# A change to a kernel

A Trainium2 kernel in raw Bass. Each change is traced through the code before it is run; then its result is given, and at the end why.

## The inputs

From the reference program:

~~~python
kernel_name = 'mk_adaln_ffn_d4_seqx_r8_6ba9fa'
~~~

The reference program's inputs, by name, type and shape:

~~~text
x: float32 [64, 32, 128]
cond_8: float32 [64, 8]
L0_cond_weight: float32 [8, 128, 128]
L0_cond_mask: float32 [128, 128]
L0_cond_bias: float32 [128]
L0_ffn_Wg: float32 [8, 128]
L0_ffn_ln_scale: float32 [8, 128]
L0_ffn_ln_bias: float32 [8, 128]
L0_ffn_W1: float32 [8, 128, 32]
L0_ffn_b1: float32 [8, 32]
L0_ffn_W2: float32 [8, 32, 128]
L0_ffn_b2: float32 [8, 128]
L1_cond_skill_gate: float32 [8, 128, 512]
L1_cond_skill_up: float32 [8, 128, 512]
L1_cond_skill_down: float32 [8, 512, 128]
L1_cond_shared_gate: float32 [128, 512]
L1_cond_shared_up: float32 [128, 512]
L1_cond_shared_down: float32 [512, 128]
L1_ffn_gate_w: float32 [128, 32]
L1_ffn_shared_gate_w: float32 [128, 256]
L1_ffn_shared_up_w: float32 [128, 256]
L1_ffn_shared_down_w: float32 [256, 128]
L1_ffn_routed_gate_w: float32 [32, 128, 256]
L1_ffn_routed_up_w: float32 [32, 128, 256]
L1_ffn_routed_down_w: float32 [32, 256, 128]
L2_cond_W_base: float32 [128, 128]
L2_cond_b_base: float32 [128]
L2_cond_As: float32 [8, 16, 128]
L2_cond_Bs: float32 [8, 128, 16]
L2_ffn_weight: float32 [128, 128]
L2_ffn_ln_gamma: float32 [128]
L2_ffn_ln_beta: float32 [128]
L3_cond_W_up: float32 [8, 256, 128]
L3_cond_b_up: float32 [8, 256]
L3_cond_W_gate: float32 [8, 256, 128]
L3_cond_b_gate: float32 [8, 256]
L3_cond_W_down: float32 [8, 128, 256]
L3_cond_b_down: float32 [8, 128]
L3_ffn_k0: bool [256, 512]
L3_ffn_k1: bool [512, 512]
L3_ffn_k2: bool [512, 128]
L3_ffn_s0: float32 []
L3_ffn_s1: float32 []
L3_ffn_s2: float32 []
~~~

## The kernel

This version passes the check below. Parts that the changes do not touch are left out, as marked.

~~~python
from contextlib import ExitStack
import numpy as np
import concourse.bass as bass
from concourse import mybir
F32 = mybir.dt.float32
F32R = mybir.dt.float32r
BF16 = mybir.dt.bfloat16
I32 = mybir.dt.int32
U8 = mybir.dt.uint8
ALU = mybir.AluOpType
ACT = mybir.ActivationFunctionType
AX_X = mybir.AxisListType.X
P = 128
NSEQ, SEQ = 64, 32
NTOK = NSEQ * SEQ
NT = NTOK // P
SPT = P // SEQ
CH = 512
NC = NTOK // CH
TPC = CH // P
E = 8
H0 = 32
I1 = 512
EF, IF = 32, 256
# ... lines 25 to 27 left out
def worst_groups(rows, experts, size):
    return (rows + experts * (size - 1)) // size
G1 = worst_groups(2 * NSEQ, E, SPT)
GF = worst_groups(NTOK, EF, P)
# ... lines 32 to 38 left out
RING = 6
MAGIC = 1.5 * 2.0 ** 23
def f32_constants():
    p = np.arange(P)[:, None]
    q = np.arange(P)[None, :]
    return {
# ... lines 45 to 49 left out
        "place": np.tile(np.arange(SPT * G1)[None, :], (P, 1)),
        "group": np.tile(np.arange(max(G1, GF, G3))[None, :], (P, 1)),
        "steps_seq": np.tile(SPT * np.arange(NSEQ // SPT)[None, :], (P, 1)),
        "rev": np.tile(EF - np.arange(EF)[None, :], (P, 1)),
# ... lines 54 to 58 left out
        "inner": np.tile((np.arange(EF * NT)[None, :] % NT != 0), (P, 1)),
    }
def bf16_constants():
    p = np.arange(P)[:, None]
    q = np.arange(P)[None, :]
    return {
        "ident": (p == q),
        "before": (p < q),
        "ones": np.ones((P, P)),
        "quad": np.concatenate([(q // SEQ == r) & (p >= 0) for r in range(SPT)], 1),
        "pair": np.concatenate([p * (q // SEQ == r) for r in range(SPT)], 1),
        "spread": np.repeat(np.arange(E)[None, :] == p, H0, 1),
    }
def packed(parts, dtype):
    at, where = 0, {}
    for name, a in parts.items():
        where[name] = (at, a.shape[1])
        at += a.shape[1]
    return np.ascontiguousarray(np.concatenate([np.asarray(a, np.float32) for a in parts.values()], 1)).astype(dtype), where
def constants():
    return packed(f32_constants(), np.float32), packed(bf16_constants(), mybir.dt.np(BF16))
class Lane:
    def __init__(self, sem):
        self.sem, self.count, self.todo, self.passed = sem, 0, [], {}
    def do(self, make, *waits):
        self.wait(*waits)
        self.count += 1
        self.todo.append(lambda e: make(e).then_inc(self.sem, 1))
        return (self.sem, self.count)
    def go(self, make, *waits):
        self.wait(*waits)
        self.todo.append(make)
    def wait(self, *waits):
        for w in waits:
            if w is None:
                continue
            if isinstance(w, list):
                self.wait(*w)
                continue
            sem, value = w
            if self.passed.get(id(sem), 0) < value:
                self.passed[id(sem)] = value
                self.todo.append(lambda e, sem=sem, value=value: e.wait_ge(sem, value))
    def last(self):
        return (self.sem, self.count) if self.count else None
    def play(self, e):
        for make in self.todo:
            make(e)
class Arrivals:
    def __init__(self, sem):
        self.sem, self.count = sem, 0
    def dma(self, lane, make, *waits):
        lane.wait(*waits)
        self.count += 16
        lane.todo.append(lambda e: make(e).then_inc(self.sem, 16))
        return (self.sem, self.count)
def bc(ap, n):
    return ap.unsqueeze(2).broadcast_to([ap.shape[0], ap.shape[1], n])
def bm(ap, m):
    return ap.unsqueeze(1).broadcast_to([ap.shape[0], m, ap.shape[1]])
def split(ap, m):
    return ap.rearrange("p (m n) -> p m n", m=m)
def tiles_of(ap):
    return ap.rearrange("(t p) d -> p t d", p=P)
def run(steps):
    last = None
    for last in steps:
        pass
    return last
def last_of(steps):
    last = None
    for last in steps:
        yield
    return last
def interleave(chains, first):
    chains, now = list(zip(chains, first)), 0
    while chains:
        chains = [(c, at) for c, at in chains if now < at or next(c, run) is not run]
        now += 1
class Core:
    pass
def start(nc, ctx, A, out, where32, where16):
    core = Core()
    core.nc, core.ctx, core.A, core.out = nc, ctx, A, out
    core.where32, core.where16 = where32, where16
    core.pe, core.act, core.dve, core.pool, core.sp = (
        Lane(semaphore(core, "done_" + n)) for n in ("pe", "act", "dve", "pool", "sp"))
    core.arrivals = {}
    memory(core)
    return core
def semaphore(core, name):
    return core.ctx.enter_context(core.nc.semaphore(name))
def arrival(core, name):
    if name not in core.arrivals:
        core.arrivals[name] = Arrivals(semaphore(core, "moved_" + name))
    return core.arrivals[name]
def move(core, lane, name, to, of, *waits):
    return arrival(core, name).dma(lane, lambda e: e.dma_start(to, of), *waits)
def gather(core, name, to, of, index, *waits):
    at = bass.IndirectOffsetOnAxis(index, 0)
    return arrival(core, name).dma(core.pool, lambda e: e.indirect_dma_start(to, None, of, at), *waits)
def scatter(core, name, to, index, of, *waits):
    at = bass.IndirectOffsetOnAxis(index, 0)
    return arrival(core, name).dma(core.pool, lambda e: e.indirect_dma_start(to, at, of, None), *waits)
def memory(core):
# ... lines 164 to 166 left out
    core.ctx.enter_context(nc.sbuf_tensor("arena", [P, (nc.sbuf_bytes_remaining - 128) // 4], F32))
    size_of = {F32: 4, F32R: 4, BF16: 2, I32: 4, U8: 1}
    top = [base]
    def put(name, shape, dt=F32, at=top):
        tensor = nc.alloc_sbuf_tensor_at(name, shape, dt, offset=at[0])
        at[0] += -(-int(np.prod(shape[1:])) * size_of[dt] // 32) * 32
        return tensor
    core.cst = put("cst", [P, sum(n for _, n in core.where32.values())])
    core.csb = put("csb", [P, sum(n for _, n in core.where16.values())], BF16)
    core.x_tok = put("x_tok", [P, NT, P])
    core.mix = put("mix", [P, NT, P])
    core.xT = put("xT", [P, NTOK])
    core.small = put("small", [P, 1376])
    core.ints = put("ints", [P, 3 * G1 + 2 * G3 + 2 * NT + GF], I32)
    core.hotb1 = put("hotb1", [P, E], BF16)
    core.hotb3 = put("hotb3", [P, E], BF16)
    core.at1 = put("at1", [P, SPT * G1], BF16)
    core.at3 = put("at3", [P, SPT * G3], BF16)
    core.rows = put("rows", [P, RING, P])
    core.rowsT = put("rowsT", [P, 3, P])
    core.gated = put("gated", [P, 2, I1])
    core.hid = put("hid", [P, 2, I1])
    core.hidT = put("hidT", [P, 2, I1])
    core.compared = put("compared", [P, NT * EF])
    core.hotF = put("hotF", [P, NT * EF], BF16)
    at = [top[0]]
    core.counts, core.running = put("counts", [P, NT * EF], at=at), put("running", [P, NT * EF], at=at)
    core.chosen = put("chosen", [P, 2, 2, CH])
    assert at[0] <= top[0] - 2 * CH * 4
    core.result = put("result", [P, 3, P])
    feed = top[0]
    core.w1f = put("w1f", [P, (EF + 1) * W1F])
    core.late = -(-(top[0] + (E + 1) * W1C * 4 - end) // (W1F * 4))
    mixture = top[0] - core.late * W1F * 4
    top = [mixture]
    core.w1c = put("w1c", [P, (E + 1) * W1C], at=top)
    assert top[0] <= end and core.late > 0
    at = [feed]
    core.l0w = put("l0w", [P, (E + 1) * P], at=at)
    core.maskT = core.l0w[:, E * P:]
    core.cond_all = put("cond_all", [P, E * NSEQ], at=at)
    core.scaled = put("scaled", [P, 2, E, CH], at=at)
    core.l0p = put("l0p", [P, L0P], at=at)
    core.w10, core.w20 = core.l0p[:, 0:E * H0], split(core.l0p[:, E * H0:E * H0 + 2 * P], 2)
    core.lnsT, core.wg0, core.b10, core.l0b = (core.l0p[:, L0P - b:L0P - a] for a, b in (
        (E + 3, 3 * E + 3), (3, E + 3), (1, 3), (0, 1)))
    core.b10s = put("b10s", [P, 2], at=at)
    core.w10s = put("w10s", [P, E * H0], at=at)
    core.w10b = put("w10b", [P, E * H0], at=at)
    core.b20 = put("b20", [E, 3 * P], at=at)
    core.b20p = put("b20p", [E, 3 * P], BF16, at=at)
    core.oh0 = put("oh0", [P, NT * E], BF16, at=at)
    core.ohT = put("ohT", [E, NTOK], BF16, at=at)
    core.h0 = put("h0", [P, 2, 2, CH], at=at)
    core.yT = put("yT", [P, NTOK], at=at)
    core.xhat = put("xhat", [P, NT, P], at=at)
    assert at[0] <= mixture, (at[0], mixture)
    core.bhi = put("bhi", [P, 2, 4 * CH], F32R, at=[mixture])
    core.blo = put("blo", [P, 2, 4 * CH], F32R, at=[mixture + 8 * CH * 4])
    at = [mixture + core.late * W1F * 4]
    core.w3c = put("w3c", [P, E * W3C], at=at)
    core.bias3 = put("bias3", [3, E * W3C], BF16, at=at)
    core.adaT = put("adaT", [P, P], at=at)
    core.wbT = put("wbT", [P, P], at=at)
    core.adbT = put("adbT", [P, P], at=at)
    core.bb2 = put("bb2", [P, P], at=at)
    core.lng2 = put("lng2", [P, 2], at=at)
    core.wraw = put("wraw", [P, P], at=at)
    core.s3 = put("s3", [P, 3], at=at)
    assert at[0] <= end, (at[0], end)
    at = [feed]
    core.wq = put("wq", [P, P], at=at)
    core.b3 = put("b3", [E, B3C], at=at)
    core.b3rest = put("b3rest", [E, 2 * B3C], at=at)
    core.b3p = put("b3p", [E, 3 * B3C], BF16, at=at)
    core.hsT = put("hsT", [P, NC, CH], at=at)
    core.kraw = put("kraw", [P, 2 * F3 + 4 * F3 + 4 * P], U8, at=at)
    core.w3a = put("w3a", [P, F3], F32R, at=at)
    core.w3b = put("w3b", [P, 4 * F3], F32R, at=at)
    core.w3d = put("w3d", [P, 4 * P], F32R, at=at)
    core.uhi = put("uhi", [P, 2, CH], F32R, at=at)
    core.ulo = put("ulo", [P, 2, CH], F32R, at=at)
    core.kf = put("kf", [P, 2 * F3], at=[at[0]])
    core.ahi = put("ahi", [P, 2, 4 * CH], F32R, at=at)
    core.alo = put("alo", [P, 2, 4 * CH], F32R, at=at)
    assert at[0] <= mixture, (at[0], mixture)
    core.bank = [core.ctx.enter_context(nc.psum_tensor(f"bank{i}", [P, CH], F32)) for i in range(8)]
    core.freed = [None] * 8
    core.small_at = core.ints_at = 0
    core.rows_free, core.rowsT_free, core.result_sent = [None] * RING, [None] * 3, [None] * 3
    core.gated_free, core.hid_free, core.hidT_free = [None] * 2, [None] * 2, [None] * 2
    def dram(name, n):
        return nc.dram_tensor(name, [n, P], F32).ap()
    core.x1_rows = dram("x1_rows", NTOK)
    core.mix1_rows = dram("mix1_rows", SPILL1 + P * G1)
    core.sorted_rows = dram("sorted_rows", P * GF)
    core.ffn1_rows = dram("ffn1_rows", P * GF)
    core.x3_rows = dram("x3_rows", NTOK)
    core.mix3_rows = dram("mix3_rows", P * G3)
def c32(core, name, rows=P):
    at, n = core.where32[name]
    return core.cst[0:rows, at:at + n]
def c16(core, name, rows=P):
    at, n = core.where16[name]
    return core.csb[0:rows, at:at + n]
def some(core, n):
    core.small_at += n
    assert core.small_at <= core.small.shape[1], core.small_at
    return core.small[:, core.small_at - n:core.small_at]
def some_ints(core, n):
    core.ints_at += n
    assert core.ints_at <= core.ints.shape[1], core.ints_at
    return core.ints[:, core.ints_at - n:core.ints_at]
def first_loads(core):
    A, sp, act = core.A, core.sp, core.act
    core.got_maps = move(core, act, "l0w", core.l0w[:, :], A["l0w"])
    core.got_xT = [move(core, sp if c % 2 == 0 else act, f"xT_{c}", core.xT[:, c * CH:(c + 1) * CH], A["xT"][:, c * CH:(c + 1) * CH])
                   for c in range(1)]
    core.got_cond_all = move(core, sp, "cond_all", core.cond_all[:, :], A["cond_all"].partition_broadcast(P))
    core.cond2 = some(core, E)
    core.got_cond = [move(core, sp, "cond_a", core.cond2[0:NSEQ, :], A["cond"]),
                     move(core, sp, "cond_b", core.cond2[NSEQ:P, :], A["cond"])]
    core.got0 = move(core, act, "l0p", core.l0p[:, :], A["l0p"])
    core.got_xT += [move(core, sp if c % 2 == 0 else act, f"xT_{c}", core.xT[:, c * CH:(c + 1) * CH], A["xT"][:, c * CH:(c + 1) * CH])
                    for c in range(1, NC)]
    core.got_b20 = move(core, act, "b20", core.b20[:, 0:P], A["b20"])
    core.got_csb = move(core, act, "csb", core.csb[:, :], A["csb"])
    core.got_cst = move(core, sp, "cst", core.cst[:, :], A["cst"])
    core.condT, core.gate_w = some(core, NSEQ), some(core, EF)
    core.got_kept = [move(core, act, "kept", to, of) for to, of in (
        (core.condT[0:E, :], A["condT"]), (core.gate_w, A["gate_w"]))][-1]
    core.got_x = move(core, sp, "x_tok", core.x_tok[:, :, :], tiles_of(A["x"]))
    core.got_w1c = {}
    for e in range(E + 1):
        core.got_w1c[e] = move(core, sp, f"w1c_{e}", core.w1c[:, e * W1C:(e + 1) * W1C], A["w1c"][e])
    core.halves = some(core, NT)
    core.have_halves = core.pool.do(lambda e: e.memset(core.halves, -0.5))
    zero = core.pool.do(lambda e: e.memset(core.rows[:, 0, :], 0.0))
    core.zeroed = move(core, sp, "zeroed", tiles_of(core.sorted_rows), bm(core.rows[:, 0, :], GF), zero)
    core.rows_free[0] = core.zeroed
# ... lines 307 to 330 left out
def bf16_parts(core, x, parts, rest, *waits):
    dve, n = core.dve, x.shape[-1]
    s = dve.do(lambda e: e.tensor_copy(parts[:, 0:n], x), *waits)
    s = dve.do(lambda e: e.tensor_tensor(rest[:, 0:n], x, parts[:, 0:n], ALU.subtract), s)
    s = dve.do(lambda e: e.tensor_copy(parts[:, n:2 * n], rest[:, 0:n]), s)
    s = dve.do(lambda e: e.tensor_tensor(rest[:, n:2 * n], rest[:, 0:n], parts[:, n:2 * n], ALU.subtract), s)
    return dve.do(lambda e: e.tensor_copy(parts[:, 2 * n:3 * n], rest[:, n:2 * n]), s)
def products(core, make, n, *waits):
    core.pe.wait(*waits)
    for i in range(n - 1):
        core.pe.go(lambda e, i=i: make(e, i))
    return core.pe.do(lambda e: make(e, n - 1))
def transposes(core, k, of, *waits):
    return products(core, lambda e, t: e.transpose(core.bank[k][:, t * P:(t + 1) * P], of(t), c32(core, "ident")),
                    TPC, *waits)
# ... lines 346 to 373 left out
    core.wpair, core.hpair, core.hfirst = some(core, 1), some(core, E), some(core, E)
# ... lines 375 to 379 left out
    core.have_pairs = dve.do(lambda e: e.tensor_scalar(core.hfirst, hot1, first, None, ALU.mult))
def route(core, hot, hotb, at, groups, columns, weights, absent):
# ... lines 382 to 385 left out
    m = products(core, lambda e, i: e.matmul(b[:, i * E:(i + 1) * E], c16(core, ("before", "ones")[i]), hotb[:, :],
                                              start=True, stop=True), 2, s, core.got_csb, core.freed[k])
    n = core.where32["steps_seq"][1]
    below = core.chosen[:, 0, 0, 0:E * n]
    ngroups, upto, place = some(core, E), some(core, E), some(core, 1)
    start, pos = some(core, E), some(core, E)
    s = dve.do(lambda e: e.tensor_tensor(split(below, E), bc(b[:, E:2 * E], n), bm(c32(core, "steps_seq"), E), ALU.is_gt), m)
    s = dve.do(lambda e: e.tensor_reduce(ngroups, split(below, E), AX_X, ALU.add), s)
    s = dve.do(lambda e: e.tensor_tensor_scan(upto, c32(core, "ones")[:, 0:E], ngroups, 0.0, ALU.mult, ALU.add), s)
    s = dve.do(lambda e: e.tensor_tensor(start, upto, ngroups, ALU.subtract), s)
    s = core.freed[k] = dve.do(lambda e: e.scalar_tensor_tensor(pos, start, float(SPT), b[:, 0:E], ALU.mult, ALU.add), s)
    yield
    s = dve.do(lambda e: e.tensor_tensor(pos, pos, hot, ALU.mult), s)
    s = dve.do(lambda e: e.tensor_reduce(place, pos, AX_X, ALU.add), s)
    if absent:
        s = dve.do(lambda e: e.tensor_tensor(place, place, c32(core, "absent"), ALU.add), s)
    have_place = s
    yield
    s = dve.do(lambda e: e.tensor_scalar(at[:, :], c32(core, "place")[:, 0:SPT * groups], place, None, ALU.is_equal), s)
    at4 = at[:, :].rearrange("p (g r) -> p r g", r=SPT)
    m = products(core, lambda e, i: e.matmul(
        b[:, 64 * (i // SPT):64 * (i // SPT) + groups],
        c16(core, ("pair", "quad")[i // SPT])[:, i % SPT * P:(i % SPT + 1) * P], at4[:, i % SPT, :],
        start=i % SPT == 0, stop=i % SPT == SPT - 1), 2 * SPT, s, core.freed[k])
    pair, filled, high = some(core, groups), some(core, groups), some(core, groups)
    src, first = some_ints(core, groups), some_ints(core, groups)
    s = dve.do(lambda e: e.tensor_copy(pair, b[:, 0:groups]), m)
    f = core.freed[k] = dve.do(lambda e: e.tensor_copy(filled, b[:, 64:64 + groups]))
    s = dve.do(lambda e: e.tensor_scalar(high, pair, float(NSEQ), -float(NSEQ), ALU.is_ge, ALU.mult), s)
    s = dve.do(lambda e: e.tensor_tensor(high, high, pair, ALU.add), s)
    have_src = dve.do(lambda e: e.tensor_scalar(src, high, float(SEQ), c32(core, "within"), ALU.mult, ALU.add), s)
    dst = scale = have_dst = None
    yield
    if weights is not None:
        dst, scale = some_ints(core, groups), some(core, groups)
        spill = c32(core, "spill")
        s = dve.do(lambda e: e.tensor_scalar(pair, pair, float(SEQ), c32(core, "within"), ALU.mult, ALU.add), have_src)
        s = dve.do(lambda e: e.tensor_tensor(pair, pair, spill, ALU.subtract), s)
        s = dve.do(lambda e: e.tensor_tensor(pair, pair, filled, ALU.mult), s, f)
        have_dst = dve.do(lambda e: e.tensor_tensor(dst, pair, spill, ALU.add), s)
        yield
        wquad, atf = core.chosen[:, 1, 0, :], core.chosen[:, 1, 1, 0:SPT * groups]
        dve.do(lambda e: e.tensor_scalar(wquad, c32(core, "quad"), weights, None, ALU.mult))
        s = dve.do(lambda e: e.tensor_copy(atf, at[:, :]))
        yield
        f4 = atf.rearrange("p (g r) -> p r g", r=SPT)
        m = products(core, lambda e, r: e.matmul(b[:, 0:groups], wquad[:, r * P:(r + 1) * P], f4[:, r, :],
                                                  start=r == 0, stop=r == SPT - 1), SPT, s, core.freed[k])
        core.freed[k] = dve.do(lambda e: e.tensor_copy(scale, b[:, 0:groups]), m)
        have_dst = [have_dst, core.freed[k]]
        yield
    past, expert = core.chosen[:, 0, 1, 0:groups * E], some(core, groups)
    s = dve.do(lambda e: e.tensor_tensor(split(past, groups), bm(upto, groups), bc(c32(core, "group")[:, 0:groups], E), ALU.is_le),
               have_place)
    s = dve.do(lambda e: e.tensor_reduce(expert, split(past, groups), AX_X, ALU.add), s)
    s = dve.do(lambda e: e.tensor_scalar(expert, expert, float(E - 1), float(columns), ALU.min, ALU.mult), s)
    s = dve.do(lambda e: e.tensor_copy(first, expert), s)
    return dict(src=src, dst=dst, scale=scale, first=first, place=place, have_src=have_src,
                have_dst=have_dst, have_first=s, have_place=have_place)
def route_mixtures(core):
    yield from choose(core)
    core.route1 = yield from route(core, core.hpair, core.hotb1, core.at1, G1, W1C, core.wpair, False)
    core.route3 = yield from route(core, core.hfirst, core.hotb3, core.at3, G3, W3C, None, True)
    wplace = core.chosen[:, 0, 0, :]
    s = core.dve.do(lambda e: e.tensor_scalar(wplace, c32(core, "quad"), core.route3["place"], None, ALU.mult),
                    core.route3["have_place"], core.pe.last())
    yield
    m = products(core, lambda e, r: e.matmul(core.bank[7][:, 0:NT], wplace[:, r * P:(r + 1) * P],
                                              c32(core, "pick")[:, r * NT:(r + 1) * NT], start=r == 0, stop=r == SPT - 1),
                     SPT, s, core.freed[7])
    core.back3 = some_ints(core, NT)
    core.have_back3 = core.freed[7] = core.dve.do(lambda e: e.tensor_scalar(
        core.back3, core.bank[7][:, 0:NT], float(SEQ), c32(core, "within"), ALU.mult, ALU.add), m)
    core.routed = core.have_back3
def layer0(core, routing, following):
    pe, act, dve, pool = core.pe, core.act, core.dve, core.pool
    yT, bank, freed = core.yT, core.bank, core.freed
    ident, nseq = c32(core, "ident"), CH // SEQ
    scaled_free, h0_free, gated_free = [None] * 2, [None] * 2, core.gated_free
    stats, best = some(core, 6 * NT), some(core, NT)
    spread = core.where16["spread"][0]
    core.have_x1 = [None] * NC
    ready = {}
    def first_matrices():
        have_w10s = pool.do(lambda e: e.tensor_tensor(split(core.w10s[:, :], E), split(core.w10, E), bc(core.lnsT[:, 0:E], H0), ALU.mult), core.got0)
        s = pool.do(lambda e: e.tensor_tensor(split(core.w10b[:, :], E), split(core.w10, E), bc(core.lnsT[:, E:2 * E], H0), ALU.mult))
        m = products(core, lambda e, h: e.matmul(bank[6][:, h:h + 1], core.w10b[:, h * P:(h + 1) * P], c32(core, "ones")[:, 0:1],
                                                 start=True, stop=True), 2, s, core.got_cst, freed[6])
        freed[6] = dve.do(lambda e: e.tensor_tensor(core.b10s[:, :], core.b10, bank[6][:, 0:2], ALU.add), m, core.got0)
        ready["first"] = [have_w10s, freed[6]]
        ready["b20"] = bf16_parts(core, core.b20[:, 0:P], core.b20p, core.b20[:, P:3 * P], core.got_b20)
    have_yT = []
    have_scaled = {}
    def scalings():
        for c in range(NC):
            for g in range(E):
                if c == 0:
                    w = core.l0w[:, g * P:(g + 1) * P]
                    dve.do(lambda e, w=w: e.tensor_tensor(w, w, core.maskT, ALU.mult), core.got_maps)
                have_scaled[c, g] = dve.do(lambda e, g=g, c=c: e.tensor_tensor(
                    split(core.scaled[:, c % 2, g, :], nseq), split(core.xT[:, c * CH:(c + 1) * CH], nseq),
                    bc(core.cond_all[:, g * NSEQ + c * nseq:g * NSEQ + (c + 1) * nseq], SEQ), ALU.mult),
                    core.got_xT[c], core.got_cond_all, scaled_free[c % 2])
                if g % 2:
                    yield
    def maps():
        for c in range(NC):
            k = 4 * (c % 2)
            for g in range(E):
                m = products(core, lambda e, _, g=g, c=c, k=k: e.matmul(
                    bank[k][:, :], core.l0w[:, g * P:(g + 1) * P], core.scaled[:, c % 2, g, :], start=g == 0, stop=g == E - 1),
                    1, have_scaled[c, g], freed[k])
                if g < E - 1 and g % 2:
                    yield
            scaled_free[c % 2] = m
            freed[k] = act.do(lambda e, c=c, k=k: e.activation(yT[:, c * CH:(c + 1) * CH], bank[k][:, :], ACT.Identity, bias=core.l0b[:, 0:1], scale=1.0), m, core.got0)
            have_yT.append(freed[k])
            yield
    def chunk(c):
        i = c % 2
        b0, b1, b2, b3 = (4 * i + k for k in range(4))
        cols = slice(c * CH, (c + 1) * CH)
        tiles = range(c * TPC, (c + 1) * TPC)
        if c == 0:
            first_matrices()
        have_lg = products(core, lambda e, t: e.matmul(bank[b2][:, t * E:(t + 1) * E], yT[:, tiles[t] * P:(tiles[t] + 1) * P], core.wg0,
                                                       start=True, stop=True), TPC, have_yT[c], core.got0, freed[b2])
        m = transposes(core, b1, lambda t: yT[:, tiles[t] * P:(tiles[t] + 1) * P], have_yT[c], core.got_cst, freed[b1])
        for t in range(TPC):
            dve.do(lambda e, t=t: e.bn_stats(stats[:, 6 * tiles[t]:6 * tiles[t] + 6], bank[b1][:, t * P:(t + 1) * P]), m)
        ok, minus, rstd = mean_rstd(core, stats[:, 6 * c * TPC:6 * (c + 1) * TPC], TPC, 1e-5, dve.last())
        oh0 = core.oh0[:, c * TPC * E:(c + 1) * TPC * E]
        tmp = some(core, TPC * E)
        hot = run(first_max(core, split(bank[b2][:, 0:TPC * E], TPC), TPC, E, best[:, c * TPC:(c + 1) * TPC], split(tmp, TPC), split(oh0, TPC), have_lg))
        freed[b2] = hot
        for t in range(TPC):
            s = dve.do(lambda e, t=t: e.tensor_scalar(
                core.xhat[:, tiles[t], :], bank[b1][:, t * P:(t + 1) * P], minus[:, t:t + 1], rstd[:, t:t + 1], ALU.add, ALU.mult), ok)
        freed[b1] = s
        yield
        half = bank[b2][0:E, 0:CH // 2].bitcast(BF16)
        m = products(core, lambda e, t: e.transpose(half[:, t * P:(t + 1) * P], oh0[:, t * E:(t + 1) * E], c16(core, "ident")),
                     TPC, hot, core.got_csb, freed[b2])
        have_ohT = freed[b2] = act.do(lambda e: e.activation(core.ohT[:, cols], half, ACT.Copy), m)
        m = transposes(core, b3, lambda t: core.xhat[:, tiles[t], :], s, freed[b3])
        have_xhT = freed[b3] = act.do(lambda e: e.activation(core.xT[:, cols], bank[b3][:, :], ACT.Copy), m)
        yield
        for h, k, k2 in ((0, b0, b2), (1, b3, b1)):
            m = products(core, lambda e, _, h=h, k=k: e.matmul(bank[k][:, :], core.w10s[:, h * P:(h + 1) * P], core.xT[:, cols],
                                                               start=True, stop=True), 1, have_xhT, ready["first"], freed[k])
            m2 = products(core, lambda e, _, h=h, k2=k2: e.matmul(
                bank[k2][:, :], core.csb[0:E, spread + h * P:spread + (h + 1) * P], core.ohT[:, cols],
                start=True, stop=True), 1, have_ohT, freed[k2])
            freed[k] = act.do(lambda e, h=h, k=k: e.activation(
                core.gated[:, h, :], bank[k][:, :], ACT.Gelu, bias=core.b10s[:, h:h + 1], scale=1.0), m, ready["first"], gated_free[h])
            have_h = freed[k2] = gated_free[h] = dve.do(lambda e, h=h, k2=k2: e.tensor_tensor(
                core.h0[:, i, h, :], core.gated[:, h, :], bank[k2][:, :], ALU.mult), freed[k], m2, h0_free[i])
        yield
        def product(e, n):
            t, n = divmod(n, 5)
            j = tiles[t]
            to = bank[b1][:, t * P:(t + 1) * P]
            if n < 2:
                return e.matmul(to, core.h0[:, i, n, t * P:(t + 1) * P], core.w20[:, n, :], start=n == 0, stop=False)
            return e.matmul(to, core.ohT[:, j * P:(j + 1) * P], core.b20p[:, (n - 2) * P:(n - 1) * P], start=False, stop=n == 4)
        m = h0_free[i] = products(core, product, 5 * TPC, have_h, ready["b20"], freed[b1])
        rows = core.x_tok[:, c * TPC:(c + 1) * TPC, :]
        s = core.have_x1[c] = freed[b1] = dve.do(lambda e: e.tensor_tensor(rows, rows, split(bank[b1][:, :], TPC), ALU.add), m, core.got_x)
        core.kept_x1 = move(core, core.sp, "x1_rows", tiles_of(core.x1_rows)[:, c * TPC:(c + 1) * TPC, :], rows, s)
    per = E // 2
    last = 2 + per * NC
    interleave([scalings(), maps(), routing, *(chunk(c) for c in range(NC)), following],
               first=[0, 2, 1, *(2 + per * (c + 1) for c in range(NC)), last])
def experts(core, n, item):
    pe, act, dve, bank, freed = core.pe, core.act, core.dve, core.bank, core.freed
    items, state = [], [dict() for _ in range(n)]
    rowsT_free, gated_free, hid_free, hidT_free = core.rowsT_free, core.gated_free, core.hid_free, core.hidT_free
    def turn(i):
        items.append(item(i))
        it, s = items[i], state[i]
        if "turned" in it:
            return
        rows, have = it["rows"]
        m = products(core, lambda e, _: e.transpose(bank[6][:, 0:P], rows, c32(core, "ident")), 1, have, core.freed[6])
        if "slot" in it:
            core.rows_free[it["slot"]] = m
        s["xT"] = core.rowsT[:, i % 3, :]
        s["have_xT"] = freed[6] = dve.do(lambda e: e.tensor_copy(s["xT"], bank[6][:, 0:P]), m, rowsT_free[i % 3])
    def first_products(i):
        it, s = items[i], state[i]
        if "turned" in it:
            s["xT"], s["have_xT"] = it["turned"]()
        width, bias = it["width"], it.get("bias")
        g = i % 2
        u, up_at = (g + 2, 0) if width == I1 else (g, width)
        reg = s["first"] = {}
        if not isinstance(it["first"], int):
            column, have = it["first"]
            pe.wait(have)
            pe.go(lambda e: reg.setdefault("v", e.value_load(column, min_val=0, max_val=it["most"])))
        else:
            reg["v"] = it["first"]
        pe.wait(it.get("have_w"), s["have_xT"], freed[g], freed[u])
        if width == I1:
            pe.go(lambda e: e.matmul(bank[g][:, :], s["xT"], it["w"][:, bass.ds(reg["v"], CH)], start=True, stop=True))
            s["gu"] = pe.do(lambda e: e.matmul(bank[u][:, :], s["xT"], it["w"][:, bass.ds(reg["v"] + CH, CH)], start=True, stop=True))
        else:
            if bias is not None:
                pe.go(lambda e: e.matmul(bank[g][:, :], c16(core, "ones")[0:3, :], bias[:, bass.ds(reg["v"], CH)], start=True, stop=False))
            s["gu"] = pe.do(lambda e: e.matmul(bank[g][:, :], s["xT"], it["w"][:, bass.ds(reg["v"], CH)], start=bias is None, stop=True))
        if "turned" not in it:
            rowsT_free[i % 3] = s["gu"]
        a = act.do(lambda e: e.activation(core.gated[:, i % 2, 0:width], bank[g][:, 0:width], it["func"]), s["gu"], gated_free[i % 2])
        d = dve.do(lambda e: e.tensor_tensor(core.hid[:, i % 2, 0:width], core.gated[:, i % 2, 0:width],
                                             bank[u][:, up_at:up_at + width], ALU.mult), a, hid_free[i % 2])
        gated_free[i % 2] = freed[u] = s["have_hid"] = d
        if g != u:
            freed[g] = a
    def turn_hidden(i):
        s, k, width = state[i], 4 + i % 2, items[i]["width"]
        m = products(core, lambda e, b: e.transpose(bank[k][:, b * P:(b + 1) * P], core.hid[:, i % 2, b * P:(b + 1) * P], c32(core, "ident")),
                     width // P, s["have_hid"], core.freed[k])
        hid_free[i % 2] = m
        s["have_hidT"] = freed[k] = act.do(lambda e: e.activation(core.hidT[:, i % 2, 0:width], bank[k][:, 0:width], ACT.Copy), m, hidT_free[i % 2])
    def second_products(i):
        it, s = items[i], state[i]
        v, width, bias = s["first"], it["width"], it.get("bias")
        to = bank[7][:, 0:P]
        pe.wait(s["have_hidT"], freed[7])
        if bias is not None:
            pe.go(lambda e: e.matmul(to, c16(core, "ones")[0:3, :], bias[:, bass.ds(v["v"] + 2 * width, P)], start=True, stop=False))
        for b in range(width // P):
            s["y"] = pe.do(lambda e, b=b: e.matmul(to, core.hidT[:, i % 2, b * P:(b + 1) * P],
                                                   it["w"][:, bass.ds(v["v"] + 2 * width + b * P, P)],
                                                   start=b == 0 and bias is None, stop=b == width // P - 1))
        hidT_free[i % 2] = s["y"]
        freed[7] = it["sink"](to, s["y"])
    turn(0)
    turn(1)
    for i in range(n + 2):
        if i + 2 < n:
            turn(i + 2)
        if i < n:
            first_products(i)
        if 0 <= i - 2 < n:
            second_products(i - 2)
        if 0 <= i - 1 < n:
            turn_hidden(i - 1)
        yield i
def gathered(core, source, route, g, *waits):
    slot = g % RING
    have = gather(core, f"rows_{slot}", core.rows[:, slot, :], source, route["src"][:, g:g + 1],
                       route["have_src"], core.rows_free[slot], *waits)
    return core.rows[:, slot, :], have
def layer1(core):
    pe, act, dve = core.pe, core.act, core.dve
    core.got_w1f, core.have_mixT, have_mix, fetched = [], [None] * NC, [None] * NT, {}
    ahead = NT // 2
    ffn = NT + G1
    groups = ffn + NT
    def mixture_item(i):
        if ahead <= i < ahead + G1:
            g, r = i - ahead, core.route1
            def send(y, m):
                slot = g % 3
                s = dve.do(lambda e: e.tensor_scalar(core.result[:, slot, :], y, r["scale"][:, g:g + 1], None, ALU.mult),
                           m, core.result_sent[slot], r["have_dst"])
                core.result_sent[slot] = scatter(core, f"scattered_{slot}", core.mix1_rows, r["dst"][:, g:g + 1], core.result[:, slot, :], s)
                return s
            return dict(width=I1, func=ACT.Gelu_apprx_tanh, rows=fetched[g], first=(r["first"][0:1, g:g + 1], r["have_first"]), most=(E - 1) * W1C, w=core.w1c[:, W1C:],
                        have_w=[core.got_w1c[e] for e in range(1, E + 1)], sink=send, slot=g % RING)
        j = i if i < ahead else i - G1
        def keep(y, m):
            have_mix[j] = dve.do(lambda e: e.tensor_copy(core.mix[:, j, :], y), m)
            return have_mix[j]
        return dict(width=I1, func=ACT.Gelu_apprx_tanh, rows=(core.x_tok[:, j, :], core.have_x1[j // TPC]), first=0, w=core.w1c, have_w=core.got_w1c[0], sink=keep)
    def ffn_item(i):
        if i < NT:
            def add(y, m):
                return dve.do(lambda e: e.tensor_tensor(core.x_tok[:, i, :], core.x_tok[:, i, :], y, ALU.add), m, core.kept_x1)
            return dict(width=IF, func=ACT.Silu, turned=lambda: (core.xT[:, i * P:(i + 1) * P], core.have_mixT[i // TPC]), first=0, w=core.w1f,
                        have_w=core.got_w1f[0], sink=add)
        g = i - NT
        def send(y, m):
            slot = g % 3
            s = dve.do(lambda e: e.tensor_copy(core.result[:, slot, :], y), m, core.result_sent[slot])
            core.result_sent[slot] = move(core, core.sp, f"sent_{slot}", core.ffn1_rows[g * P:(g + 1) * P], core.result[:, slot, :], s)
            return s
        return dict(width=IF, func=ACT.Silu, rows=fetched[g], first=(core.firstF[0:1, g:g + 1], core.have_firstF), most=(EF - 1) * W1F,
                    w=core.w1f[:, W1F:], have_w=core.got_routed, sink=send, slot=g % RING)
    chosen_free = {}
    def load(c):
        return [move(core, core.sp, f"chosen_{k}_{c % 2}", split(core.chosen[:, c % 2, k, :], TPC),
                     tiles_of(core.mix1_rows[k * NTOK + c * CH:k * NTOK + (c + 1) * CH]), chosen_free.get(c % 2, core.routed), core.result_sent)
                for k in range(2)]
    def add(c, got):
        part = core.mix[:, c * TPC:(c + 1) * TPC, :]
        s = dve.do(lambda e: e.tensor_tensor(part, part, split(core.chosen[:, c % 2, 0, :], TPC), ALU.add), got, have_mix[c * TPC:(c + 1) * TPC])
        chosen_free[c % 2] = dve.do(lambda e: e.tensor_tensor(part, part, split(core.chosen[:, c % 2, 1, :], TPC), ALU.add), s)
        return chosen_free[c % 2]
    def turn(c, s):
        k = 4 + c % 2
        m = transposes(core, k, lambda t: core.mix[:, c * TPC + t, :], s, core.freed[k])
        core.have_mixT[c] = core.freed[k] = act.do(lambda e: e.activation(core.xT[:, c * CH:(c + 1) * CH], core.bank[k][:, :], ACT.Copy), m)
    core.bestF = some(core, NT)
    def choose_experts(c):
        tiles, cols = slice(c * TPC, (c + 1) * TPC), slice(c * TPC * EF, (c + 1) * TPC * EF)
        have_lg = products(core, lambda e, t: e.matmul(
            core.bank[6][:, t * EF:(t + 1) * EF], core.xT[:, (c * TPC + t) * P:(c * TPC + t + 1) * P], core.gate_w, start=True, stop=True),
            TPC, core.have_mixT[c], core.got_kept, core.freed[6])
        core.have_hotF = core.freed[6] = run(first_max(
            core, split(core.bank[6][:, 0:TPC * EF], TPC), TPC, EF, core.bestF[:, tiles], split(core.compared[:, cols], TPC),
            split(core.hotF[:, cols], TPC), have_lg))
    def sum_chunk(c):
        s = add(c, loaded[c])
        if c + 2 < NC:
            loaded[c + 2] = load(c + 2)
        yield
        turn(c, s)
        yield
        choose_experts(c)
    begins = {ahead + G1 + 4: 0, ahead + G1 + 5: 1, ahead + G1 + 7: 2, ffn + 1: 3}
    loaded, summing, routing = {}, [], route_tokens(core)
    for i in experts(core, groups + GF, lambda i: mixture_item(i) if i < ffn else ffn_item(i - ffn)):
        if i == ahead - 4:
            core.layer0_done = [pe.last(), dve.last(), act.last()]
        g = i - (ahead - 4)
        for coming in range(RING - 3) if g == 0 else [g + RING - 4] if g > 0 else []:
            if coming < G1:
                fetched[coming] = gathered(core, core.x1_rows, core.route1, coming, core.kept_x1)
        if 0 <= g < EF + 1 - core.late:
            core.got_w1f.append(move(core, core.sp, "w1f" if g else "w1f_shared", core.w1f[:, g * W1F:(g + 1) * W1F], core.A["w1f"][g], core.layer0_done))
        if i == ahead + G1 + 2:
            loaded = {0: load(0), 1: load(1)}
        if i in begins:
            summing.append(sum_chunk(begins[i]))
        for chain in summing:
            next(chain, None)
        if i == ffn + 1:
            core.mixture_done = [pe.last(), dve.last(), act.last()]
            layer1_weights(core)
        if i == ffn + 3:
            core.mix_turned, core.counts_free = pe.last(), list(chosen_free.values())
        if i > ffn + 3:
            for _ in range(12):
                next(routing, None)
        g = i - (groups - RING)
        if g == 0:
            run(routing)
        if 0 <= g < GF:
            slot = g % RING
            have = move(core, core.sp, f"sorted_{slot}", core.rows[:, slot, :], core.sorted_rows[g * P:(g + 1) * P], core.sorts, core.rows_free[slot])
            fetched[g] = (core.rows[:, slot, :], have)
        if i == groups:
            core.xT_free = pe.last()
        yield
    core.ffn1_sent = list(core.result_sent)
def layer1_weights(core):
    A, done = core.A, core.mixture_done
    for i in range(EF + 1 - core.late, EF + 1):
        late = move(core, core.sp, "late", core.w1f[:, i * W1F:(i + 1) * W1F], A["w1f"][i], done)
    core.got_routed = [core.got_w1f[-1], late]
    core.got2 = [move(core, core.sp, "w2", to, of, done) for to, of in (
        (core.adaT[:, :], A["adaT"]), (core.wbT[:, :], A["wbT"]), (core.adbT[:, :], A["adbT"]),
        (core.bb2[:, :], A["bb2"].partition_broadcast(P)), (core.lng2[:, :], A["lng2"]), (core.wraw[:, :], A["wraw"]))][-1]
    core.got_s3 = [move(core, core.sp, "s3", core.s3[:, i:i + 1], A[f"s{i}"].partition_broadcast(P), done) for i in range(3)][-1]
    for i in range(E):
        core.got_w3c = move(core, core.sp, "w3c", core.w3c[:, i * W3C:(i + 1) * W3C], A["w3c"][i], done)
def route_tokens(core):
    dve, bank = core.dve, core.bank
    tmp, hotb, hot = core.compared, core.hotF, core.have_hotF
    score = some(core, NT)
    core.sorts = [None] * 4
    have_score = core.act.do(lambda e: e.activation(score, core.bestF, ACT.Sigmoid), hot)
    before = products(core, lambda e, i: e.matmul(bank[3][:, :], c16(core, "before"), hotb[:, :], start=True, stop=True), 1, hot, core.freed[3])
    total = products(core, lambda e, i: e.matmul(bank[2][:, :], c16(core, "ones"), hotb[:, :], start=True, stop=True), 1, core.freed[2])
    tot, cum = core.counts, core.running
    s = core.freed[2] = dve.do(lambda e: e.tensor_copy(split(tot[:, :], EF).rearrange("p e j -> p j e"), split(bank[2][:, :], NT)),
                               total, core.counts_free)
    s = dve.do(lambda e: e.tensor_tensor_scan(cum[:, :], c32(core, "inner"), tot[:, :], 0.0, ALU.mult, ALU.add), s)
    yield
    counts = split(cum[:, :], EF)[:, :, NT - 1]
    ngroups, upto, start = some(core, EF), some(core, EF), some(core, EF)
    b = dve.do(lambda e: e.tensor_tensor(tot[:, :], cum[:, :], tot[:, :], ALU.subtract), s)
    a = dve.do(lambda e: e.tensor_scalar(ngroups, counts, 1.0 / P, (P - 1) / P - 0.498, ALU.mult, ALU.add), s)
    a = dve.do(lambda e: e.tensor_scalar(ngroups, ngroups, MAGIC, None, ALU.add), a)
    a = dve.do(lambda e: e.tensor_scalar(ngroups, ngroups, MAGIC, None, ALU.subtract), a)
    a = dve.do(lambda e: e.tensor_tensor_scan(upto, c32(core, "ones")[:, 0:EF], ngroups, 0.0, ALU.mult, ALU.add), a)
    a = dve.do(lambda e: e.tensor_tensor(start, upto, ngroups, ALU.subtract), a)
    yield
    a = dve.do(lambda e: e.scalar_tensor_tensor(split(tot[:, :], EF), bc(start, NT), float(P), split(tot[:, :], EF), ALU.mult, ALU.add), a, b)
    yield
    a = dve.do(lambda e: e.tensor_tensor(split(cum[:, :], NT), split(tot[:, :], EF).rearrange("p e j -> p j e"), split(bank[3][:, :], NT), ALU.add), a, before)
    core.freed[3] = a
    yield
    a = dve.do(lambda e: e.tensor_tensor(cum[:, :], cum[:, :], hotb[:, :], ALU.mult), a)
    place, core.placeF = some(core, NT), some_ints(core, NT)
    a = dve.do(lambda e: e.tensor_reduce(place, split(cum[:, :], NT), AX_X, ALU.add), a)
    a = core.have_placeF = dve.do(lambda e: e.tensor_copy(core.placeF, place), a)
    for c in range(NC):
        part = core.mix[:, c * TPC:(c + 1) * TPC, :]
        have_rows = dve.do(lambda e, c=c, part=part: e.tensor_tensor(part, part, bc(score[:, c * TPC:(c + 1) * TPC], P), ALU.mult), have_score, core.mix_turned)
        for j in range(c * TPC, (c + 1) * TPC):
            core.sorts[j % 4] = scatter(core, f"sort_{j % 4}", core.sorted_rows, core.placeF[:, j:j + 1], core.mix[:, j, :], a, have_rows, core.zeroed)
    yield
    core.firstF = some_ints(core, GF)
    expert = some(core, GF)
    at = 0
    while at < GF:
        m = min(NT, GF - at)
        past = tmp[:, 0:m * EF]
        a = dve.do(lambda e, at=at, m=m, past=past: e.tensor_tensor(
            split(past, m), bm(upto, m), bc(c32(core, "group")[:, at:at + m], EF), ALU.is_le), a)
        a = dve.do(lambda e, at=at, m=m, past=past: e.tensor_reduce(expert[:, at:at + m], split(past, m), AX_X, ALU.add), a)
        at += m
        yield
    a = dve.do(lambda e: e.tensor_scalar(expert, expert, float(EF - 1), float(W1F), ALU.min, ALU.mult), a)
    core.have_firstF = dve.do(lambda e: e.tensor_copy(core.firstF, expert), a)
def layer2(core):
    A, pe, act, dve, bank, freed = core.A, core.pe, core.act, core.dve, core.bank, core.freed
    done = [pe.last(), dve.last(), act.last()]
    core.got_k = [move(core, core.sp, "k", core.kraw[:, at:at + n], A[name], done) for name, at, n in (
        ("k0", 0, 2 * F3), ("k1", 2 * F3, 4 * F3), ("k2", 6 * F3, 4 * P))][-1]
    got_b3 = move(core, core.sp, "b3", core.b3[:, :], A["b3"], done)
    s = bf16_parts(core, core.b3[:, :], core.b3p, core.b3rest, got_b3)
    for part in range(3):
        for i in range(E):
            core.have_bias3 = move(core, core.sp, "bias3", core.bias3[part:part + 1, i * W3C:i * W3C + B3C],
                                        core.b3p[i:i + 1, part * B3C:(part + 1) * B3C], s, core.dve.last())
    wx, absw, beta, inv = some(core, NSEQ), some(core, 1), some(core, 1), some(core, 1)
    m = products(core, lambda e, i: e.matmul(bank[7][:, 0:NSEQ], c32(core, "rank_up", E), core.condT[0:E, :],
                                              start=True, stop=True), 1, core.got_kept, core.freed[7])
    s = freed[7] = dve.do(lambda e: e.tensor_scalar(wx, bank[7][:, 0:NSEQ], 2.0, None, ALU.mult), m)
    have_wx = s
    s = dve.do(lambda e: e.tensor_reduce(absw, core.wraw[:, :], AX_X, ALU.add, apply_absolute_value=True), core.got2)
    m = products(core, lambda e, i: e.matmul(bank[7][:, 0:1], c32(core, "ones"), absw, start=True, stop=True), 1, s, core.freed[7])
    have_beta = freed[7] = dve.do(lambda e: e.tensor_scalar(beta, bank[7][:, 0:1], 1.0 / (P * P), None, ALU.mult), m)
    s = dve.do(lambda e: e.tensor_scalar(inv, beta, 1e-5, None, ALU.add), have_beta)
    s = dve.do(lambda e: e.reciprocal(inv, inv), s)
    s = dve.do(lambda e: e.tensor_scalar(core.wq[:, :], core.wraw[:, :], inv, MAGIC, ALU.mult, ALU.add), s)
    s = dve.do(lambda e: e.tensor_scalar(core.wq[:, :], core.wq[:, :], MAGIC, -1.0, ALU.subtract, ALU.max), s)
    have_wq = dve.do(lambda e: e.tensor_scalar(core.wq[:, :], core.wq[:, :], 1.0, None, ALU.min), s)
    y = [(core.gated, core.hid)[c % 2][:, c // 2, :] for c in range(NC)]
    peak = some(core, NC)
    core.have_x2 = []
    xnT = core.mix[:, :, :].rearrange("p a b -> p (a b)")
    have_xn = []
    stats = some(core, 6 * NT)
    have_rows = [None] * NC
    def bring(c):
        have_rows[c] = [gather(core, f"back_{c * TPC + t}", y[c][:, t * P:(t + 1) * P], core.ffn1_rows,
                               core.placeF[:, c * TPC + t:c * TPC + t + 1], core.ffn1_sent, done, core.have_placeF)
                        for t in range(TPC)]
    def chunk(c):
        b0, b1, nseq = 2 * c, 2 * c + 1, CH // SEQ
        tiles, cols = range(c * TPC, (c + 1) * TPC), slice(c * CH, (c + 1) * CH)
        rows = core.x_tok[:, c * TPC:(c + 1) * TPC, :]
        s = dve.do(lambda e: e.tensor_tensor(rows, rows, split(y[c], TPC), ALU.add), have_rows[c])
        yield
        m = transposes(core, b0, lambda t: core.x_tok[:, tiles[t], :], s, freed[b0])
        yield
        have_xT = freed[b0] = act.do(lambda e: e.activation(core.xT[:, cols], bank[b0][:, :], ACT.Copy), m, core.xT_free)
        yield
        m = products(core, lambda e, _: e.matmul(bank[b1][:, :], core.adaT[:, :], core.xT[:, cols], start=True, stop=True), 1, have_xT, core.got2, freed[b1])
        yield
        have_hs = freed[b1] = dve.do(lambda e: e.tensor_tensor(
            split(core.hsT[:, c, :], nseq), split(bank[b1][:, :], nseq), bc(wx[:, c * nseq:(c + 1) * nseq], SEQ), ALU.mult), m, have_wx)
        yield
        def product(e, n):
            t, n = divmod(n, 2)
            to = bank[b0][:, t * P:(t + 1) * P]
            if n == 0:
                return e.matmul(to, core.xT[:, tiles[t] * P:(tiles[t] + 1) * P], core.wbT[:, :], start=True, stop=False)
            return e.matmul(to, core.hsT[:, c, t * P:(t + 1) * P], core.adbT[:, :], start=False, stop=True)
        m = products(core, product, 2 * TPC, have_hs, freed[b0])
        yield
        s = freed[b0] = dve.do(lambda e: e.tensor_tensor(
            split(y[c], TPC), split(bank[b0][:, :], TPC), bm(core.bb2[:, :], TPC), ALU.add), m)
        for t in range(TPC):
            dve.do(lambda e, t=t: e.bn_stats(stats[:, 6 * tiles[t]:6 * tiles[t] + 6], y[c][:, t * P:(t + 1) * P]), s)
        ok, minus, rstd = mean_rstd(core, stats[:, 6 * c * TPC:6 * (c + 1) * TPC], TPC, 1e-3, dve.last())
        yield
        yield
        for t in range(TPC):
            tile = y[c][:, t * P:(t + 1) * P]
            s = dve.do(lambda e, t=t, tile=tile: e.tensor_scalar(tile, tile, minus[:, t:t + 1], rstd[:, t:t + 1], ALU.add, ALU.mult), ok)
        yield
        m = transposes(core, b1, lambda t: y[c][:, t * P:(t + 1) * P], s, freed[b1])
        yield
        s = freed[b1] = act.do(lambda e: e.activation(
            xnT[:, cols], bank[b1][:, :], ACT.Identity, bias=core.lng2[:, 1:2], scale=core.lng2[:, 0:1]), m, core.sorts)
        yield
        have_xn.append(dve.do(lambda e: e.tensor_reduce(peak[:, c:c + 1], xnT[:, cols], AX_X, ALU.max, apply_absolute_value=True), s))
    for c in range(NC):
        bring(c)
    interleave([chunk(c) for c in range(NC)], first=[2 * c for c in range(NC)])
    core.xT_free = pe.last()
    top, topr, gmax, ginv, back = some(core, 1), some(core, 1), some(core, 1), some(core, 1), some(core, 1)
    s = dve.do(lambda e: e.tensor_reduce(top, peak, AX_X, ALU.max), have_xn)
# ... lines 885 to 892 left out
    def quantised(c):
# ... lines 894 to 903 left out
        core.kept_x3 = move(core, core.sp, "x3_rows", tiles_of(core.x3_rows)[:, c * TPC:(c + 1) * TPC, :], rows, s)
    interleave([quantised(c) for c in range(NC)], first=range(NC))
    core.mix_free = pe.last()
def signs(core):
    dve, kf, s3 = core.dve, core.kf, core.s3
    sign, twice, minus, size = (some(core, 2) for _ in range(4))
    core.last_scale = some(core, 1)
# ... lines 911 to 926 left out
    core.have_signs = dve.do(lambda e: e.tensor_scalar(core.w3d[:, :], core.kraw[:, 6 * F3:], 2.0, -1.0, ALU.mult, ALU.add))
# ... lines 928 to 930 left out
    def item(g):
        def send(y, m):
            slot = g % 3
            s = core.dve.do(lambda e: e.tensor_copy(core.result[:, slot, :], y), m, core.result_sent[slot])
            core.result_sent[slot] = move(core, core.sp, f"sent_{slot}", core.mix3_rows[g * P:(g + 1) * P], core.result[:, slot, :], s)
            return s
        return dict(width=I3, func=ACT.Silu, bias=core.bias3, rows=fetched[g], first=(r["first"][0:1, g:g + 1], r["have_first"]), most=(E - 1) * W3C, w=core.w3c,
                    have_w=[core.got_w3c, core.have_bias3], sink=send, slot=g % RING)
    def fetch(g):
        if g < G3:
            fetched[g] = gathered(core, core.x3_rows, r, g, core.kept_x3)
# ... lines 942 to 948 left out
def layer3_ffn(core):
# ... lines 950 to 953 left out
    def next_bank():
        used[0] += 1
        return used[0] % 6
    u_free = [None] * 2
    done = [pe.last(), dve.last(), act.last()]
    have_u = [None] * NC
    have_a = [[None] * 4 for _ in range(NC)]
    have_b = [[None] * 4 for _ in range(NC)]
    a_free, b_free = [done] * 2, [done] * 2
    bhi, blo = core.bhi, core.blo
    def halves_of(to_hi, to_lo, k, m, *waits):
        s = act.do(lambda e: e.activation(to_hi, bank[k][:, :], ACT.Relu), m, *waits)
        freed[k] = dve.do(lambda e: e.scalar_tensor_tensor(to_lo, bank[k][:, :], 0.0, to_hi.bitcast(F32), ALU.max, ALU.subtract), s)
        return freed[k]
    def input_(c):
        k = next_bank()
        m = transposes(core, k, lambda t: u[:, c * TPC + t, :], got[c * TPC:(c + 1) * TPC], core.freed[k])
        h = act.do(lambda e: e.activation(core.uhi[:, c % 2, :], bank[k][:, :], ACT.Copy), m, u_free[c % 2])
        have_u[c] = freed[k] = dve.do(lambda e: e.tensor_tensor(core.ulo[:, c % 2, :], bank[k][:, :], core.uhi[:, c % 2, :].bitcast(F32), ALU.subtract), h)
    def first(c, f):
        k = next_bank()
        m = products(core, lambda e, i: e.matmul(
            bank[k][:, :], core.w3a[:, f * P:(f + 1) * P], (core.uhi, core.ulo)[i][:, c % 2, :], start=i == 0, stop=i == 1),
            2, have_u[c], core.have_signs, core.freed[k])
        at = slice(f * CH, (f + 1) * CH)
        have_a[c][f] = halves_of(core.ahi[:, c % 2, at], core.alo[:, c % 2, at], k, m, a_free[c % 2])
        u_free[c % 2] = m
    def second(c, f):
        k = next_bank()
        def product(e, i):
            b, half = divmod(i, 2)
            return e.matmul(bank[k][:, :], core.w3b[:, b * F3 + f * P:b * F3 + (f + 1) * P],
                            (core.ahi, core.alo)[half][:, c % 2, b * CH:(b + 1) * CH], start=i == 0, stop=i == 7)
# ... lines 987 to 993 left out
        def product(e, i):
            t, n = divmod(i, 8)
            b, half = divmod(n, 2)
            return e.matmul(bank[k][:, t * P:(t + 1) * P], (bhi, blo)[half][:, c % 2, b * CH + t * P:b * CH + (t + 1) * P],
                            core.w3d[:, b * P:(b + 1) * P], start=n == 0, stop=n == 7)
# ... lines 999 to 1003 left out
    for f in range(4):
        first(0, f)
    for c in range(NC):
        if c + 1 < NC:
            input_(c + 1)
        for f in range(4):
            second(c, f)
            for g in ((0, 1), (2,), (3,), ())[f]:
                if c + 1 < NC:
                    first(c + 1, g)
        if c:
            third(c - 1)
    third(NC - 1)
    core.sp.wait(core.stored)
def build(nc, A, out, where32, where16):
# ... lines 1019 to 1032 left out
    def get(n):
        return np.asarray(x[n])
    def side(blocks):
        a = blocks.reshape(*blocks.shape[:-2], -1, P, blocks.shape[-1])
        return np.moveaxis(a, -3, -2).reshape(*blocks.shape[:-2], P, -1)
    def turned(a):
        return np.swapaxes(a, -1, -2)
# ... lines 1040 to 1070 left out
def kernel(**inputs):
# ... lines 1072 to 1075 left out
    A = {n: nc.dram_tensor(f"in_{n}", a.shape, mybir.dt.from_np(a.dtype), kind="ExternalInput").ap()
         for n, a in arrays.items()}
    out = nc.dram_tensor("out_x", (NTOK, P), F32, kind="ExternalOutput").ap()
# ... lines 1079 to 1082 left out
~~~

## The check

Each version is built for the chip and then run in the instruction-level simulator with its race detector on. The run must end, and the outputs must be finite and agree with the reference within bounds. A version can fail by a data race, a semaphore race, a deadlock, NaN or inf, wrong values, a read of memory that it has not written, or a refusal by the build. The simulator fills memory that was never written with NaN and refuses most reads of bytes that still belong to an earlier tile.

## Change 1, to the kernel above

~~~diff
--- before.py
+++ after.py
@@ -523,6 +523,7 @@
                 core.xhat[:, tiles[t], :], bank[b1][:, t * P:(t + 1) * P], minus[:, t:t + 1], rstd[:, t:t + 1], ALU.add, ALU.mult), ok)
         freed[b1] = s
         yield
+        yield
         half = bank[b2][0:E, 0:CH // 2].bitcast(BF16)
         m = products(core, lambda e, t: e.transpose(half[:, t * P:(t + 1) * P], oh0[:, t * E:(t + 1) * E], c16(core, "ident")),
                      TPC, hot, core.got_csb, freed[b2])
@@ -553,7 +554,7 @@
         s = core.have_x1[c] = freed[b1] = dve.do(lambda e: e.tensor_tensor(rows, rows, split(bank[b1][:, :], TPC), ALU.add), m, core.got_x)
         core.kept_x1 = move(core, core.sp, "x1_rows", tiles_of(core.x1_rows)[:, c * TPC:(c + 1) * TPC, :], rows, s)
     per = E // 2
-    last = 2 + per * NC
+    last = 17
     interleave([scalings(), maps(), routing, *(chunk(c) for c in range(NC)), following],
                first=[0, 2, 1, *(2 + per * (c + 1) for c in range(NC)), last])
 def experts(core, n, item):
@@ -727,7 +728,7 @@
         if i == ffn + 3:
             core.mix_turned, core.counts_free = pe.last(), list(chosen_free.values())
         if i > ffn + 3:
-            for _ in range(12):
+            for _ in range(4):
                 next(routing, None)
         g = i - (groups - RING)
         if g == 0:
~~~

### Trace

1. Hunk by hunk.
   - Hunk 1 adds one `yield` in `chunk(c)` after `freed[b1] = s`. Each chunk goes from 4 segments to 5.
   - Hunk 2 sets `last` from `2 + per * NC` = 2 + 4*4 = 18 to 17, which is when `following` begins.
   - Hunk 3 advances `route_tokens` by 4 steps per item instead of 12.

   No buffer, shape or operand changes.

2. Timetable. `interleave` advances each started chain once per `now`, in list order, with the chunks ahead of `following`. Chunks start at 6, 10, 14 and 18. With five segments, chunk 0 ends at 10, chunk 1 at 14, chunk 2 at 18 and chunk 3 at 22. Before the change chunk 3 ended at 21. The call of `layer0` is left out. `layer1` is the printed generator that sets `layer0_done` and uses `kept_x1`, so it fits `following`. Its item i is recorded at now = 17 + i, formerly 18 + i.

3. Do the early items find their inputs? Items 0 to 7 use `core.have_x1[j // TPC]` for chunks 0 and 1, assigned at now 10 and 14. `turn(0)` runs at 17. Chunk 3's value is first needed by item 12 + G1, far later. These are closed by `rows=(core.x_tok[:, j, :], core.have_x1[j // TPC])`.

4. Does the extra `yield` expose a PSUM bank? For chunk 3, banks 4 to 7 interleave with `turn` (6), `turn_hidden` (4, 5) and `second_products` (7). Logits in bank 6 and transposes in bank 5 are both consumed before the yield. The next segment waits on `freed[b2]` again. Later banks are filled and evacuated inside one segment, and only SBUF values (such as `oh0`, `xhat`, `h0`) cross yields. `gated` is guarded by the shared `gated_free`. No new bank hazard appears.

5. What does i == ahead - 4 = 4 capture? It falls at now 21, where chunk 3 has only made `h0`. Its last segment, the products from `h0`, `w20`, `ohT` and `b20p`, comes at 22. So `core.layer0_done = [pe.last(), dve.last(), act.last()]` omits those products. Can `w1f` loads overwrite their operands?
   - The g = 0 load covers the start of `feed`, which is `l0w`. The size W1F is left out, but the first block's columns `2 * width + b * P + P` imply 768 floats, against 1152 in `l0w`. The last map, at now 17, is covered by `pe.last()`.
   - The g = 1 load is queued at now 22, after chunk 3's `x1_rows` move in the same SP list. SP has by then waited for the DVE add that follows the products.

   This suspicion closes through SP's earlier wait.

6. Which `kept_x1` do the first gathers take? At i = 4, g = 0, `for coming in range(RING - 3)` issues gathers 0, 1 and 2 with `core.kept_x1`. The move assigned last is chunk 2's (now 18), so the value is 3 * 16 = 48. Chunk 3's move, giving 64, is appended at now 22. Formerly i = 4 stood at 22 and chunk 3 had moved at 21, so these gathers waited for 64.

7. Does another wait cover rows 1536 to 2047? The gather waits on `route["have_src"]`, a routing result, and `rows_free[slot]`: slot 0 names `zeroed`, slots 1 and 2 none. Pool's other listed work does not depend on chunk 3's final add. `src` can name any of 64 sequences, 16 of them in chunk 3. Gathers 0 to 2 therefore read `x1_rows` while SP's DMA of its last quarter is neither finished nor ordered. The Trainium skill's DMA page says that only the full completion semaphore orders a DMA reading what another writes. Gather 3, at now 22, waits for 64, too late for the first three.

8. The semaphore has a fault too. All four moves increment `moved_x1_rows`, and nothing holds the fourth behind Pool's wait for 48. The same DMA page warns that increments from a later DMA in flight can fill a shared count. Unwritten DRAM rows may also carry NaN onwards.

9. Hunk 3. GF = (2048 + 32*127)//128 = 47, so the last loop has 3 trips and `route_tokens` 8 yields. Advances start at i = ffn + 4, four each, and finish by ffn + 6. `run(routing)` at groups - 6 = ffn + 10 is a backstop. Bank 3 stays held across yields, but FFN items of width 256 use banks 0 and 1 (`g + 2` only for I1). Harmless.

10. Weighing: the missing edge between three gathers and chunk 3's store holds on every schedule. It is an unordered DRAM read and write. The shared-count semaphore race and possible NaN accompany it and rank behind. The forecast is a data race on `x1_rows`.

Verdict before the run: it fails with a data race (chance of passing: 4 in 100).

### Result

The version produced NaN or inf.

~~~text
NonfiniteError: x1_rows has 12288 nan elements, 75% of the runs that the gather moves
~~~

## Trying a fix

Steps 6 and 7 found this fault. The message's 12288 NaN elements of `x1_rows` are 96 rows of 128, or three 32-row sequences: 75% of one 128-row gather. Its wait of 48 omits chunk 3, so `ahead - 4` must become `ahead - 3`, at now 22.

~~~diff
--- before.py
+++ after.py
@@ -709,7 +709,7 @@
     loaded, summing, routing = {}, [], route_tokens(core)
     for i in experts(core, groups + GF, lambda i: mixture_item(i) if i < ffn else ffn_item(i - ffn)):
-        if i == ahead - 4:
+        if i == ahead - 3:
             core.layer0_done = [pe.last(), dve.last(), act.last()]
-        g = i - (ahead - 4)
+        g = i - (ahead - 3)
         for coming in range(RING - 3) if g == 0 else [g + RING - 4] if g > 0 else []:
             if coming < G1:
~~~

At now 22 chunk 3 runs before `following`, so item 5 sees `kept_x1` at 64, all four moves, and `layer0_done` includes the last products. `fetched[0]` is set in item 5, one before item 6 asks for it; each later gather still has three items in hand. `w1f` loads start one item later and end well before `ffn`. The remaining risk is a left-out caller or a second fault behind the NaN. Chance of passing: 90 in 100.

The patched version passed the check.

The run bears out that the wait of 48 was the fault; the patched version was not run on a chip. The patch cures it and keeps all three hunks. It gives up one item of lead for the gathers and `w1f` loads. The "must" is too strong: `last` back at 18 would also do. "each later gather still has three items in hand" is false for gather 1: issued in item 5, asked for by item 7, two.

## Why change 1 failed

The rule that decides is the one from the Trainium skill's DMA page in step 7: where nothing else proves that DMA complete, a read of what another DMA writes needs that DMA's full completion count, so in this kernel the handle must be captured after the last store is recorded. Before the change, `last` = 18 put item 4 at 22, one step after chunk 3 had ended at 21. A chip would be harmed: the gather could fetch stale DRAM rows.

The trace in hindsight. Steps 6 and 7 reach the cause. Step 10 misranks it: "The forecast is a data race", with NaN "behind". It assumed that the missing edge would be reported before the data it lets through. Step 8 said only that rows "may also carry NaN".

The printed code showed more. `dram("x1_rows", NTOK)` has no earlier writer, and the check states that unwritten memory is NaN. An early gather that picks any sequence from 48 up reads NaN if it runs before the last store. That it picks one depends on the routing, but 16 of 64 sequences qualify.

The shared-count fault in step 8 is real by the DMA page. The patched version lacks it at these gathers, because 64 is the total of all four moves. The counts in steps 2, 5 and 9 hold on recount.

To carry over. When a change shifts stages in a build-time interleave, recompute at which step each shared handle such as `core.kept_x1` is last assigned and captured. If the missed producer is the first writer of a fresh DRAM tensor, weigh NaN above a reported race.
